# A change to a kernel

A Trainium2 kernel in Tile for eight cores. Each change is traced through the code before it is run; then its result is given, and at the end why.

## The inputs

From the reference program:

~~~python
kernel_name = 'mk_xattn_ffn_d1_seqx_r4_1ec210'
~~~

The reference program's inputs, by name, type and shape, before any split over the cores:

~~~text
x: bfloat16 [4, 512, 512]
ctx_512: bfloat16 [4, 1601, 128]
L0_xattn_Wq: bfloat16 [2048, 512]
L0_xattn_w_kc_q: bfloat16 [16, 128, 384]
L0_xattn_w_kc_kv: bfloat16 [16, 128, 128]
L0_xattn_W_qr: bfloat16 [16, 384, 64]
L0_xattn_W_kr: bfloat16 [16, 128, 64]
L0_xattn_Wo: bfloat16 [512, 2048]
L0_ffn_router_w: bfloat16 [512, 8]
L0_ffn_router_b: bfloat16 [8]
L0_ffn_expert_w: bfloat16 [8, 512, 512]
L0_ffn_expert_b: bfloat16 [8, 512]
L0_ffn_proj_w: bfloat16 [512, 512]
L0_ffn_proj_b: bfloat16 [512]
L0_ffn_norm_w: bfloat16 [512]
~~~

## The kernel

This version passes the check below. Parts that the changes do not touch are left out, as marked.

~~~python
from contextlib import ExitStack
import ml_dtypes
import numpy as np
import concourse.bass as bass
from concourse import mybir
from concourse.replica_groups import get_cc_xor_peer_info
BF = mybir.dt.bfloat16
F32 = mybir.dt.float32
U32 = mybir.dt.uint32
I32 = mybir.dt.int32
ACT = mybir.ActivationFunctionType
ALU = mybir.AluOpType
PSUM = bass.MemoryType.PSUM
H, KD, DC, CQ, R = 16, 128, 128, 384, 64
D, L, E = 512, 1601, 8
NT = 13
Z_MIN, Z_MAX = 1e-25, 1e30
LAST = L - 12 * 128
def input_shard_spec():
    return {}
def _tables():
    bf = ml_dtypes.bfloat16
    inv = (1.0 / 10000.0 ** (np.arange(0, CQ, 2, dtype=np.float32) / CQ)).astype(np.float32)
# ... lines 24 to 26 left out
    half = CQ // 2
    sgn = np.concatenate([sin[:, half:], -sin[:, :half]], axis=1)
    qt = np.stack([cos.T.reshape(128, 3, 512), sgn.T.reshape(128, 3, 512)], axis=2)
    inv = (1.0 / 10000.0 ** (np.arange(0, DC, 2, dtype=np.float32) / DC)).astype(np.float32)
    f = np.arange(NT * 128, dtype=np.float32)[:, None] * inv[None, :]
    sin = np.repeat(np.sin(f), 2, axis=-1)
    cos = np.repeat(np.cos(f), 2, axis=-1)
    ss = np.concatenate([-sin[:, : DC // 2], sin[:, DC // 2 :]], axis=1)
    head = np.stack([cos[:1536].reshape(128, 12, DC), ss[:1536].reshape(128, 12, DC)], axis=1)
# ... lines 36 to 41 left out
def _exact_path(tc, ins, outs, d):
# ... lines 43 to 46 left out
    with ExitStack() as st:
        c1 = st.enter_context(tc.tile_pool(name="xc", bufs=1))
        w = st.enter_context(tc.tile_pool(name="xw", bufs=1))
        ps = st.enter_context(tc.tile_pool(name="xps", bufs=2, space=PSUM))
        psc = st.enter_context(tc.tile_pool(name="xpsc", bufs=1, space=PSUM))
        def load(name, shape, src, dt=BF):
            t = c1.tile(shape, dt, name="x_" + name)
            nc.sync.dma_start(t[:], src)
            return t
        idb = load("idb", [128, 128], d["idb"][:, :])
        idf = load("idf", [128, 128], d["idf"][:, :], F32)
        iota = load("iota", [128, E], d["iota"][:, :], F32)
        ktab = load("ktab", [128, 2, NT, DC], d["ktab"][:, :, :, :])
# ... lines 60 to 62 left out
        rbb = load("rbb", [128, E], ins["L0_ffn_router_b"][:].unsqueeze(0).broadcast_to([128, E]))
        prb = load("prb", [128, D], ins["L0_ffn_proj_b"][:].unsqueeze(0).broadcast_to([128, D]))
        nwb = load("nwb", [128, D], ins["L0_ffn_norm_w"][:].unsqueeze(0).broadcast_to([128, D]))
# ... lines 66 to 75 left out
        def rstd(var, eps):
            ve = w.tile([128, 1], F32, name="x_ve")
            nc.vector.tensor_scalar(ve[:], var, eps, None, ALU.add)
            rs = w.tile([128, 1], F32, name="x_rs")
            nc.gpsimd.tensor_tensor(rs[:], ve[:], neghalf[:], ALU.pow)
            return rs
        def layernorm(src, dt, name):
            s6 = w.tile([128, 6], F32, name="x_s6")
            nc.vector.bn_stats(s6[:], src)
            mv = w.tile([128, 2], F32, name="x_mv")
            nc.vector.bn_aggr(mv[:], s6[:])
            rs = rstd(mv[:, 1:2], 1e-5)
            o = w.tile([128, D], dt, name=name)
            nc.vector.tensor_scalar(o[:], src, mv[:, 0:1], rs[:], ALU.subtract, ALU.mult)
# ... lines 90 to 101 left out
        with tc.For_i(0, 16, 1) as T:
            b = T // 4
            xt = w.tile([128, D], BF, name="x_xt")
            nc.sync.dma_start(xt[:], x_d[bass.ds(T * 128, 128), :])
            raw = w.tile([128, NT, DC], BF, name="x_raw")
            nc.sync.dma_start(
                raw[:, 0:12, :], ins["ctx_512"][bass.ds(b, 1), 0:1536, :].rearrange("b (p t) d -> p (b t) d", p=128)
            )
            nc.sync.dma_start(
                raw[0:LAST, 12, :], ins["ctx_512"][bass.ds(b, 1), 1536:L, :].rearrange("b l d -> (b l) d")
            )
            qt = w.tile([128, 3, 2, 128], BF, name="x_qt")
            nc.sync.dma_start(qt[:], d["qtab"][:, :, :, bass.ds((T % 4) * 128, 128)])
            xn = layernorm(xt[:], BF, "x_xn")
            xnT = transposed([xn[:, c * 128 : c * 128 + 128] for c in range(4)], idb, BF, "x_xnT")
            ra = w.tile([128, NT, DC], BF, name="x_ra")
            rb = w.tile([128, NT, DC], BF, name="x_rb")
            kv = w.tile([128, NT, DC], BF, name="x_kv")
            kvT = w.tile([128, NT * 128], BF, name="x_kvT")
            for p, t0, t1 in ((128, 0, 12), (LAST, 12, 13)):
                s = (slice(0, p), slice(t0, t1))
                nc.vector.tensor_tensor(ra[s], raw[s], ktab[0:p, 0, t0:t1, :], ALU.mult)
                nc.vector.tensor_tensor(
                    rb[0:p, t0:t1, 0:64], raw[0:p, t0:t1, 64:128], ktab[0:p, 1, t0:t1, 0:64], ALU.mult
                )
                nc.vector.tensor_tensor(
                    rb[0:p, t0:t1, 64:128], raw[0:p, t0:t1, 0:64], ktab[0:p, 1, t0:t1, 64:128], ALU.mult
                )
                nc.vector.tensor_tensor(kv[s], ra[s], rb[s], ALU.add)
            for t in range(NT):
                p = 128 if t < 12 else LAST
                pk = ps.tile([128, 128], BF, name="x_pk", tag="xp")
                nc.tensor.transpose(pk[:, 0:p], kv[0:p, t, :], idb[0:p, 0:p])
                nc.vector.tensor_copy(kvT[:, t * 128 : t * 128 + p], pk[:, 0:p])
            acc = w.tile([128, D], F32, name="x_acc")
            nc.gpsimd.tensor_copy(acc[:], xt[:])
            with tc.For_i(0, H, 1) as h:
                wq = w.tile([128, D], BF, name="x_wq")
                nc.sync.dma_start(wq[:], ins["L0_xattn_Wq"][bass.ds(h * 128, 128), :])
                wkq = w.tile([128, CQ], BF, name="x_wkq")
                nc.sync.dma_start(wkq[:], ins["L0_xattn_w_kc_q"][bass.ds(h, 1), :, :].rearrange("h k q -> (h k) q"))
                wr = w.tile([128, 2, 3 * R], BF, name="x_wr")
                wrv = ins["L0_xattn_W_qr"][bass.ds(h, 1), :, :].rearrange("h (p c) r -> p (h c r)", c=3)
# ... lines 145 to 147 left out
                wk = w.tile([128, R], BF, name="x_wk")
                nc.sync.dma_start(wk[:], ins["L0_xattn_W_kr"][bass.ds(h, 1), :, :].rearrange("h d r -> (h d) r"))
                wv = w.tile([128, DC], BF, name="x_wv")
                nc.sync.dma_start(wv[:], ins["L0_xattn_w_kc_kv"][bass.ds(h, 1), :, :].rearrange("h k d -> (h k) d"))
                wo = w.tile([128, 4, KD], BF, name="x_wo")
                nc.sync.dma_start(
                    wo[:], ins["L0_xattn_Wo"][:, bass.ds(h * 128, 128)].rearrange("(c p) k -> p c k", p=128)
                )
                wqT = transposed([wq[:, c * 128 : c * 128 + 128] for c in range(4)], idb, BF, "x_wqT")
                wkT = transposed([wk[:]], idb, BF, "x_wkT")
                wvT = transposed([wv[:]], idb, BF, "x_wvT")
                woT = transposed([wo[:, c, :] for c in range(4)], idb, BF, "x_woT")
                pq = ps.tile([128, 128], F32, name="x_pq", tag="xp")
                for c in range(4):
                    cs = slice(c * 128, c * 128 + 128)
                    nc.tensor.matmul(pq[:], wqT[:, cs], xnT[:, cs], start=c == 0, stop=c == 3)
                qT = w.tile([128, 128], BF, name="x_qT")
                nc.vector.tensor_copy(qT[:], pq[:])
                rp = w.tile([128, 3, 2, 128], BF, name="x_rp")
                for c in range(3):
                    pb = ps.tile([128, 128], F32, name="x_pb", tag="xp")
                    nc.tensor.matmul(pb[:], wkq[:, c::3], qT[:], start=True, stop=True)
                    qb = w.tile([128, 128], BF, name="x_qb")
                    nc.vector.tensor_copy(qb[:], pb[:])
                    nc.vector.tensor_tensor(
                        rp[:, c], qb[:].unsqueeze(1).broadcast_to([128, 2, 128]), qt[:, c], ALU.mult
                    )
                pr = ps.tile([128, 128], F32, name="x_pr", tag="xp")
                for n in range(6):
                    c, v = n // 2, n % 2
                    nc.tensor.matmul(pr[0:64], wr[:, v, c * R : c * R + R], rp[:, c, v], start=n == 0, stop=n == 5)
                qr = w.tile([128, 128], BF, name="x_qr")
                nc.vector.tensor_copy(qr[0:64], pr[0:64])
                pa = ps.tile([128, 128], F32, name="x_pa", tag="xp")
                nc.tensor.matmul(pa[:], wkT[0:64, 0:128], qr[0:64], start=True, stop=True)
                qa = w.tile([128, 128], BF, name="x_qa")
                nc.vector.tensor_copy(qa[:], pa[:])
                S = psc.tile([128, 2048], F32, name="x_S")
                for o in range(0, L, 512):
                    m = min(512, L - o)
                    nc.tensor.matmul(S[:, o : o + m], qa[:], kvT[:, o : o + m], start=True, stop=True)
# ... lines 189 to 196 left out
                nc.vector.tensor_scalar(Pn[:], P[:], rz[:], None, ALU.mult)
                PT = w.tile([128, NT, 128], BF, name="x_PT")
                for t in range(NT):
                    p = 128 if t < 12 else LAST
                    pp = ps.tile([128, 128], BF, name="x_pp", tag="xp")
                    nc.tensor.transpose(pp[0:p], Pn[:, t * 128 : t * 128 + p], idb[:])
                    nc.vector.tensor_copy(PT[0:p, t, :], pp[0:p])
                pc = ps.tile([128, 128], F32, name="x_pc", tag="xp")
                for t in range(NT):
                    p = 128 if t < 12 else LAST
                    nc.tensor.matmul(pc[:], kv[0:p, t, :], PT[0:p, t, :], start=t == 0, stop=t == NT - 1)
# ... lines 208 to 215 left out
                nc.vector.tensor_tensor(acc[:], acc[:], po[:], ALU.add)
# ... lines 217 to 224 left out
            nc.vector.tensor_tensor(lg[:], plg[:], rbb[:], ALU.add)
# ... lines 226 to 235 left out
            ds = w.tile([128, 1], F32, name="x_ds")
            nc.vector.tensor_scalar(ds[:], ed[:], 1.0, None, ALU.add)
            w1 = w.tile([128, 1], F32, name="x_w1")
            nc.vector.reciprocal(w1[:], ds[:])
            w2 = w.tile([128, 1], F32, name="x_w2")
            nc.vector.tensor_tensor(w2[:], ed[:], w1[:], ALU.mult)
            fw = w.tile([128, E], F32, name="x_fw")
            fw2 = w.tile([128, E], F32, name="x_fw2")
            nc.vector.tensor_scalar(fw[:], iota[:], i8f[:, 0:1], w1[:], ALU.is_equal, ALU.mult)
            nc.vector.tensor_scalar(fw2[:], iota[:], i8f[:, 1:2], w2[:], ALU.is_equal, ALU.mult)
            nc.vector.tensor_tensor(fw[:], fw[:], fw2[:], ALU.add)
            cb = w.tile([128, D], F32, name="x_cb")
            nc.gpsimd.memset(cb[:], 0.0)
            for e in range(E):
# ... lines 250 to 255 left out
                nc.vector.scalar_tensor_tensor(cb[:], sl[:], fw[:, e : e + 1], cb[:], ALU.mult, ALU.add)
            cbb = w.tile([128, D], BF, name="x_cbb")
            nc.vector.tensor_copy(cbb[:], cb[:])
            cbT = transposed([cbb[:, c * 128 : c * 128 + 128] for c in range(4)], idb, BF, "x_cbT")
# ... lines 260 to 263 left out
            nc.vector.tensor_tensor(y[:], py[:], xn2[:], ALU.add)
            nc.vector.tensor_tensor(y[:], y[:], prb[:], ALU.add)
# ... lines 266 to 269 left out
            nc.vector.tensor_scalar(ms[:], ss[:], 1.0 / D, None, ALU.mult)
            rr = rstd(ms[:], 1e-6)
            nc.vector.tensor_tensor(y[:], y[:], nwb[:], ALU.mult)
            o = w.tile([128, D], BF, name="x_o")
            nc.vector.scalar_tensor_tensor(o[:], y[:], rr[:], acc[:], ALU.mult, ALU.add)
            nc.sync.dma_start(out_d[bass.ds(T * 128, 128), :], o[:])
def kernel(tc, ins, outs):
    nc = tc.nc
    qt_np, kt_np, sel_np = _tables()
    qtab_d = nc.inline_tensor(qt_np, name="qtab")
    ktab_d = nc.inline_tensor(kt_np, name="ktab")
    sel_d = nc.inline_tensor(sel_np, name="bsel")
    idb_d = nc.inline_tensor(np.eye(128).astype(ml_dtypes.bfloat16), name="idb")
    idf_d = nc.inline_tensor(np.eye(128).astype(np.float32), name="idf")
    iota_d = nc.inline_tensor(np.tile(np.arange(E, dtype=np.float32), (128, 1)), name="iota")
    x_d = ins["x"][:, :, :].flatten_outer_dims()
    ctx_d = ins["ctx_512"]
    wq_d = ins["L0_xattn_Wq"]
    wkcq_d = ins["L0_xattn_w_kc_q"]
    wkckv_d = ins["L0_xattn_w_kc_kv"]
    wqr_v = ins["L0_xattn_W_qr"][:, :, :].rearrange("h (p c) r -> p h (c r)", c=3)
    wkr_d = ins["L0_xattn_W_kr"]
    wo_d = ins["L0_xattn_Wo"]
    ovw = outs[0][:, :, :].flatten_outer_dims().rearrange("(r t p) f -> t p r f", t=2, p=128)
    pid = nc.sync.partition_id()
    batch = pid // 2
    top = ExitStack()
    with top:
        const = top.enter_context(tc.tile_pool(name="const", bufs=1))
        work = top.enter_context(tc.tile_pool(name="work", bufs=2))
        pbuf = top.enter_context(tc.tile_pool(name="pbuf", bufs=2))
        ff = top.enter_context(tc.tile_pool(name="ff", bufs=1))
        at = top.enter_context(tc.tile_pool(name="at", bufs=2))
        stS = ExitStack()
        psS = stS.enter_context(tc.tile_pool(name="psS", bufs=2, space=PSUM, side="right"))
        psO = top.enter_context(tc.tile_pool(name="psO", bufs=2, space=PSUM))
        phP = ExitStack()
        psP = phP.enter_context(tc.tile_pool(name="psP", bufs=2, space=PSUM))
        pp = phP.enter_context(tc.tile_pool(name="pp", bufs=1))
        pw = phP.enter_context(tc.tile_pool(name="pw", bufs=2))
        x_t = const.tile([128, 2, D], BF, name="x_t")
        nc.sync.dma_start(x_t[:], x_d[bass.ds(pid * 256, 256), :].rearrange("(t p) n -> p t n", p=128))
        idb = const.tile([128, 128], BF, name="idb_t")
        nc.sync.dma_start(idb[:], idb_d[:, :])
        wkr = pp.tile([128, H, R], BF, name="wkr")
# ... lines 315 to 351 stand in the diff
        load_r(3)
        woT = const.tile([128, H, D], BF, name="woT")
        for g in range(4):
            nc.sync.dma_start_transpose(woT[:, 4 * g : 4 * g + 4, :], wo_d[:, g * 512 : g * 512 + 512])
        ew = ff.tile([128, E, 4, D], BF, name="ew")
        for e in range(E):
            nc.sync.dma_start(ew[:, e], ins["L0_ffn_expert_w"][e, :, :].rearrange("(c p) f -> p c f", p=128))
        pwt = ff.tile([128, 4, D], BF, name="pwt")
        nc.sync.dma_start(pwt[:], ins["L0_ffn_proj_w"][:, :].rearrange("(c p) f -> p c f", p=128))
        sel = ff.tile([128, E, 128], BF, name="sel")
        nc.sync.dma_start(sel[:], sel_d[:, :, :])
        eb = ff.tile([128, D], BF, name="eb")
        nc.gpsimd.memset(eb[:], 0.0)
        nc.sync.dma_start(eb[0:E], ins["L0_ffn_expert_b"][:, :])
        rwb = ff.tile([128, 4, E], BF, name="rwb")
        nc.sync.dma_start(rwb[:], ins["L0_ffn_router_w"][:, :].rearrange("(c p) e -> p c e", p=128))
        rbb = ff.tile([128, E], BF, name="rbb")
        nc.sync.dma_start(rbb[:], ins["L0_ffn_router_b"][:].unsqueeze(0).broadcast_to([128, E]))
        prb = ff.tile([128, D], BF, name="prb")
        nc.sync.dma_start(prb[:], ins["L0_ffn_proj_b"][:].unsqueeze(0).broadcast_to([128, D]))
        nwb = ff.tile([128, D], BF, name="nwb")
        nc.sync.dma_start(nwb[:], ins["L0_ffn_norm_w"][:].unsqueeze(0).broadcast_to([128, D]))
        iota = ff.tile([128, E], F32, name="iota_t")
        nc.sync.dma_start(iota[:], iota_d[:, :])
        neghalf = const.tile([128, 2], F32, name="neghalf")
        nc.gpsimd.memset(neghalf[:], -0.5)
        ones = const.tile([128, 128], BF, name="ones")
        nc.gpsimd.memset(ones[:], 1.0)
        econst = const.tile([128, 1], F32, name="econst")
        nc.gpsimd.memset(econst[:], float(np.e))
        warm = const.tile([128, 1], F32, name="warm")
        nc.scalar.activation(warm[:], neghalf[:, 0:1], ACT.Exp)
        def rstd_of(var_ap, eps, n, tag):
            ve = work.tile([128, n], F32, name=tag + "_ve")
            nc.vector.tensor_scalar(ve[:], var_ap, eps, None, ALU.add)
            rs = work.tile([128, n], F32, name=tag + "_rs")
            nc.gpsimd.tensor_tensor(rs[:], ve[:], neghalf[:, 0:n], ALU.pow)
            return rs
        xn = pp.tile([128, 2, D], BF, name="xn")
        mv = work.tile([128, 2, 2], F32, name="mv1")
        for t in range(2):
            st = work.tile([128, 6], F32, name="st1")
            nc.vector.bn_stats(st[:], x_t[:, t, :])
            nc.vector.bn_aggr(mv[:, t, :], st[:])
        xnT = pp.tile([128, 4, 256], BF, name="xnT")
        for t in range(2):
            rs1 = rstd_of(mv[:, t, 1:2], 1e-5, 1, f"ln1{t}")
            nc.vector.tensor_scalar(xn[:, t, :], x_t[:, t, :], mv[:, t, 0:1], rs1[:], ALU.subtract, ALU.mult)
            pxt = psO.tile([128, 4, 128], BF, name="pxt", tag="O")
            for cc in range(4):
                nc.tensor.transpose(pxt[:, cc, :], xn[:, t, cc * 128 : cc * 128 + 128], idb[:])
            dst = xnT[:, :, t * 128 : t * 128 + 128]
            if t == 0:
                nc.scalar.copy(dst, pxt[:])
            else:
                nc.vector.tensor_copy(dst, pxt[:])
        kv = const.tile([128, NT, 130], BF, name="kv")
# ... lines 409 to 451 stand in the diff
                        nc.tensor.matmul(
                            pq[:, i, :],
                            wqT[g][:, cc, (i0 + i) * 128 : (i0 + i) * 128 + 128],
                            xnT[:, cc, :],
                            start=cc == 0,
                            stop=cc == 3,
                        )
                if g == 0 or i0 == 0:
                    nc.scalar.copy(qTs[g][:, i0 : i0 + 2], pq[:])
# ... lines 461 to 472 stand in the diff
                        nc.tensor.matmul(
                            pb[:, i, :], wkcq[g][:, i0 + i, c::3], qTs[g][:, i0 + i, :], start=True, stop=True
                        )
                    qb = pw.tile([128, 2, 256], BF, name="qb", bufs=3)
                    if g == 1 and c == 1:
# ... lines 478 to 516 stand in the diff
            pa = [pbank(2) for _ in range(2)]
            for j in range(2):
                for s in range(2):
                    nc.tensor.matmul(
                        pa[s][:, j, :],
                        wkrT[64 * s : 64 * s + 64, 2 * g + j, :],
                        qr[64 * s : 64 * s + 64, j, :],
                        start=True,
                        stop=True,
                    )
            for s in range(2):
                dst = qa[g][:, :, s : s + 3 : 2, :].rearrange("p t h q -> p h t q")
                src = pa[s][:].rearrange("p h (t q) -> p h t q", t=2)
                if s == 0:
                    nc.scalar.copy(dst, src)
                else:
# ... lines 533 to 544 stand in the diff
                if gi < 6:
                    for k in range(2):
                        lt = 2 * gi + k
                        nc.tensor.matmul(S[:, k, :], kvT[:, lt * 128 : lt * 128 + 128], mov, start=True, stop=True)
                    nc.scalar.activation(P[:, 2 * gi : 2 * gi + 2, :], S[:], ACT.Exp)
                else:
                    nc.tensor.matmul(S[0:LAST, 0, :], kvT[:, 1536:L], mov, start=True, stop=True)
# ... lines 552 to 558 stand in the diff
                O = psO.tile([128, 2, 129], F32, name="O", tag="O")
                for s in range(2):
                    i = 2 * jj + s
                    for lt in range(NT):
                        p = 128 if lt < 12 else LAST
                        nc.tensor.matmul(
                            O[:, s, :],
                            P[0:p, lt, i * 128 : i * 128 + 128],
                            kv[0:p, lt, 0:129],
                            start=lt == 0,
                            stop=lt == NT - 1,
                        )
                        n += 1
                        if n % 9 == 0:
                            yield
                rz = rzall[:, 4 * u + 2 * jj : 4 * u + 2 * jj + 2]
                nc.vector.reciprocal(rz, O[:, :, 128])
                nc.vector.tensor_tensor(
                    ctxn[:, 2 * jj : 2 * jj + 2, :],
                    O[:, :, 0:128],
                    rz.unsqueeze(2).broadcast_to([128, 2, 128]),
                    ALU.mult,
                )
            yield
            pt = psO.tile([128, 512], BF, name="pt", tag="O")
            for i in range(4):
                nc.tensor.transpose(pt[:, i * 128 : i * 128 + 128], ctxn[:, i, :], idb[:])
            cT = at.tile([128, 4, 128], BF, name="cT")
            nc.vector.tensor_copy(cT[:].rearrange("p a b -> p (a b)"), pt[:])
# ... lines 588 to 594 stand in the diff
            lTs[u] = lT
# ... lines 596 to 608 stand in the diff
        everys = []
        def ffn_pre(t):
            x1 = aw.tile([128, D], F32, name="x1")
            nc.vector.tensor_tensor(x1[:], ao[t][:], x_t[:, t, :], ALU.add)
            st = work.tile([128, 6], F32, name="st2")
            nc.vector.bn_stats(st[:], x1[:])
            mv2 = work.tile([128, 2], F32, name="mv2")
            nc.vector.bn_aggr(mv2[:], st[:])
            rs = rstd_of(mv2[:, 1:2], 1e-5, 1, "ln2")
            xh = aw.tile([128, D], BF, name="xh")
            nc.vector.tensor_scalar(xh[:], x1[:], mv2[:, 0:1], rs[:], ALU.subtract, ALU.mult)
            px = psA.tile([128, 2, 4, 128], BF, name="px", tag=f"A{t}")
            for c in range(4):
                nc.tensor.transpose(px[:, 0, c, :], xh[:, c * 128 : c * 128 + 128], idb[:])
            xn2 = aw.tile([128, D], F32, name="xn2")
            nc.vector.tensor_scalar(xn2[:], x1[:], mv2[:, 0:1], rs[:], ALU.subtract, ALU.mult)
            xl = aw.tile([128, D], BF, name="xl")
            nc.vector.tensor_tensor(xl[:], xn2[:], xh[:], ALU.subtract)
            for c in range(4):
                nc.tensor.transpose(px[:, 1, c, :], xl[:, c * 128 : c * 128 + 128], idb[:])
            xT = aw.tile([128, 2, 4, 128], BF, name="xT")
            nc.vector.tensor_copy(xT[:], px[:])
            xn2b = aw.tile([128, D], F32, name="xn2b")
            nc.gpsimd.tensor_tensor(xn2b[:], xn2[:], prb[:], ALU.add)
            plg = psA.tile([128, E], F32, name="plg", tag=f"A{t}")
            for n in range(8):
                nc.tensor.matmul(plg[:], xT[:, n // 4, n % 4, :], rwb[:, n % 4, :], start=n == 0, stop=n == 7)
            lg = work.tile([128, E], F32, name="lg")
            nc.vector.tensor_tensor(lg[:], plg[:], rbb[:], ALU.add)
            m8 = work.tile([128, 8], F32, name="m8")
            nc.vector.max(m8[:], lg[:])
            i8 = work.tile([128, 8], U32, name="i8")
            nc.vector.max_index(i8[:], m8[:], lg[:])
            dd = work.tile([128, 1], F32, name="dd")
            nc.vector.tensor_tensor(dd[:], m8[:, 1:2], m8[:, 0:1], ALU.subtract)
            ed = work.tile([128, 1], F32, name="ed")
            nc.gpsimd.tensor_tensor(ed[:], econst[:], dd[:], ALU.pow)
# ... lines 646 to 648 left out
            ds = work.tile([128, 1], F32, name="ds")
            nc.vector.tensor_scalar(ds[:], ed[:], 1.0, None, ALU.add)
            nc.vector.reciprocal(w[:, 0:1], ds[:])
            nc.vector.tensor_tensor(w[:, 1:2], ed[:], w[:, 0:1], ALU.mult)
# ... lines 653 to 655 left out
            nc.vector.tensor_scalar(fw1[:], iota[:], i8f[:, 0:1], w[:, 0:1], ALU.is_equal, ALU.mult)
            nc.vector.tensor_scalar(fw2[:], iota[:], i8f[:, 1:2], w[:, 1:2], ALU.is_equal, ALU.mult)
            nc.vector.tensor_tensor(fw, fw1[:], fw2[:], ALU.add)
            pw_ = psA.tile([128, 128], BF, name="pw_", tag=f"A{t}")
            nc.tensor.transpose(pw_[:], fwp[t][:], idb[:])
# ... lines 661 to 669 left out
        def ffn_main(t, cc):
# ... lines 671 to 674 left out
            for e0 in range(0, E, 2):
                for k in range(2):
                    e = e0 + k
                    ph = psF[0].tile([128, 4, 128], F32, name="ph", tag="F")
                    for f in range(4):
                        fs = slice(f * 128, f * 128 + 128)
# ... lines 681 to 690 left out
                    sl = aw.tile([128, 4, 128], BF, name="sl", bufs=6)
# ... lines 692 to 696 left out
                    sw = aw.tile([128, 4, 128], BF, name="sw", bufs=3)
                    nc.vector.tensor_tensor(
                        sw[:], sl[:], fwB[:, e, :].unsqueeze(1).broadcast_to([128, 4, 128]), ALU.mult
# ... lines 700 to 702 left out
                    else:
                        nacc = aw.tile([128, 4, 128], BF, name="acc", bufs=3)
                        nc.vector.tensor_tensor(nacc[:], sw[:], acc[:], ALU.add)
# ... lines 706 to 709 left out
            halves = [slice(0, D // 2), slice(D // 2, D)]
# ... lines 711 to 714 left out
            for k, hs in enumerate(halves):
                if k == 0:
                    po = psA.tile([128, D // 2], F32, name="po", tag=f"A{t}")
                else:
                    po = psO.tile([128, D // 2], F32, name="po", tag="O")
                for c in range(4):
                    nc.tensor.matmul(po[:], acc[:, c, :], pwt[:, c, hs], start=c == 0, stop=c == 3)
                nc.vector.tensor_tensor(y[:, hs], po[:], xn2b[:, hs], ALU.add)
                nc.scalar.activation(sq[:, hs], y[:, hs], ACT.Square, accum_out=ss[k][:])
                if k == 0:
                    se = work.tile([128, 1], F32, name="se")
                    nc.vector.tensor_scalar(se[:], ss[0][:], 1e-6 * D, None, ALU.add)
            rr = work.tile([128, 1], F32, name="rr")
            if last:
                sa = work.tile([128, 1], F32, name="sa")
                last_act.append(nc.scalar.activation(sa[:], ss[1][:], ACT.Sqrt, bias=se[:]))
                nc.vector.reciprocal(rr[:], sa[:])
            else:
                sa = work.tile([128, 1], F32, name="sa")
                nc.gpsimd.tensor_tensor(sa[:], ss[1][:], se[:], ALU.add)
                nc.gpsimd.tensor_tensor(rr[:], sa[:], neghalf[:, 0:1], ALU.pow)
            for hs in halves:
                nc.vector.tensor_tensor(yw[:, hs], y[:, hs], nws[:, hs], ALU.mult)
            if last:
                pieces = [(hs, 0, everys[1 + k], cc.sems[1 + k]) for k, hs in enumerate(halves)]
            else:
                pieces = [(slice(0, D), 32, everys[0], cc.sems[0])]
            mines = []
            for n, (hs, extra, ev, sem) in enumerate(pieces):
                w = hs.stop - hs.start
                mine = aw.tile([128, w + extra], BF, name=f"mine{t}{n}", bufs=1)
                mines.append(mine)
                if extra:
                    okl = work.tile([128, 32], F32, name="okl")
                    nc.vector.tensor_scalar(okl[:], rzall[:], 1.0 / Z_MAX, None, ALU.is_ge)
                    nc.vector.scalar_tensor_tensor(mine[:, w:], rzall[:], 1.0 / Z_MIN, okl[:], ALU.is_le, ALU.mult)
                nc.vector.scalar_tensor_tensor(mine[:, 0:w], yw[:, hs], rr[:], x1[:, hs], ALU.mult, ALU.add)
            for arm in tc.SwitchCoreId([mybir.EngineType.Pool], n=128):
                r = arm.logical % 8
                if r == 0:
                    incs = sum(
                        get_cc_xor_peer_info(arm.logical + k, k, node_id_4=arm.node_id_4).peer_dma_mask.bit_count()
                        for k in range(1, 8)
                    )
                    cc.wait_entry_barrier(synchronizes=[ev[:] for _, _, ev, _ in pieces])
                    for mine, (_, _, ev, sem) in zip(mines, pieces):
                        nc.gpsimd.tensor_copy(ev[:, 0, :], mine[:])
                        cc.wait_inc(sem, incs, acquire=[ev[:]])
                else:
                    peer = get_cc_xor_peer_info(arm.logical, r, node_id_4=arm.node_id_4)
                    for mine, (_, _, ev, sem) in zip(mines, pieces):
                        cc.remote_dma(
                            ev[:, r, :],
                            mine[:],
                            remote_sem=sem,
                            pid=peer.peer_pid,
                            routing_id=peer.peer_routing_id,
                            dma_engine_mask=peer.peer_dma_mask,
                        )
            for hs, _, ev, _ in pieces:
                nc.sync.dma_start(ovw[t][:, :, hs], ev[:, :, 0 : hs.stop - hs.start])
        def drain(*gens):
# ... lines 777 to 790 stand in the diff
                    yield from stage1(g + 1)
                yield from stage3(g)
                if g < 3:
                    yield from stage2(g + 1)
        def attention():
            tails = iter(())
            for u in range(8):
                for P in scores(u):
                    next(tails, None)
                    yield u
                drain(tails)
                tails = pv(u, P)
            stS.close()
            psF.append(top.enter_context(tc.tile_pool(name="psF", bufs=4, space=PSUM, side="right", reuse_waits="tile")))
            drain(tails)
            yield 8
        qs = qpieces()
        pending = []
        wo_next = 0
# ... lines 810 to 816 stand in the diff
                    next(qs)
                except StopIteration:
                    open_p = False
                    phP.close()
                    psA = top.enter_context(tc.tile_pool(name="psA", bufs=1, space=PSUM, reuse_waits="tile"))
                    ao = [psA.tile([128, 512], F32, name="ao0", tag="A0"), None]
                    aw = top.enter_context(tc.tile_pool(name="aw", bufs=2, reuse_waits="tile"))
                    nws = aw.tile([128, D], F32, name="nws", bufs=1)
                    nc.gpsimd.tensor_scalar(nws[:], nwb[:], float(D) ** 0.5, None, ALU.mult)
                    for n, w in enumerate((D + 32, D // 2, D // 2)):
                        ev = aw.tile([128, 8, w], BF, name=f"every{n}", bufs=1)
                        nc.gpsimd.memset(ev[:], 1.0)
                        everys.append(ev)
                    fwp = [aw.tile([128, 128], BF, name=f"fwp{t}", bufs=1) for t in range(2)]
                    for t in range(2):
                        nc.gpsimd.memset(fwp[t][:], 0.0)
                    peb = psA.tile([128, 4, 128], BF, name="peb", tag="A1")
                    for c in range(4):
                        nc.tensor.transpose(peb[:, c, :], eb[:, c * 128 : c * 128 + 128], idb[:])
                    ebT = aw.tile([128, 4, E], F32, name="ebT", bufs=1)
                    nc.vector.tensor_copy(ebT[:], peb[:, :, 0:E])
                    ao[1] = psA.tile([128, 512], F32, name="ao1", tag="A1")
            if open_p:
                pass
            elif wo_next in lTs:
                wo(wo_next)
                wo_next += 1
        while wo_next < 8:
            wo(wo_next)
            wo_next += 1
        groups = [list(range(8))]
        with tc.collective(replica_groups=groups, shared_outs=[ev[:] for ev in everys], sems=3) as cc:
            ffn_main(0, cc)
            ffn_main(1, cc)
        pf = psO.tile([128, 8, 32], F32, name="pf", tag="O")
        nc.tensor.matmul(pf[:], ones[:], everys[0][:, :, D : D + 32], start=True, stop=True)
        nok = work.tile([128, 1], F32, name="nok")
# ... lines 854 to 864 left out
    with tc.If(unsafe > 0):
        _exact_path(tc, ins, outs, dict(qtab=qtab_d, ktab=ktab_d, sel=sel_d, idb=idb_d, idf=idf_d, iota=iota_d))
~~~

## The check

Each version is built for the chip and then run in the instruction-level simulator with its race detector on. The run must end, and the outputs must be finite and agree with the reference within bounds. A version can fail by a data race, a semaphore race, a deadlock, NaN or inf, wrong values, a read of memory that it has not written, or a refusal by the build. The simulator fills memory that was never written with NaN and refuses most reads of bytes that still belong to an earlier tile. Tile gives a tile its slot at its first write; tiles of one tag take their slots in the order in which the code first writes them, while other ready work may be reordered; a deadlock over slots is found when the kernel is built. The race detector takes semaphore waits and drains, with what follows from them, as order. Queue order serves between TensorE's matmuls and transposes, except in the row-tile case below; on another engine it does not order a compute instruction's write after an earlier compute instruction's read, whatever the distance. It also counts as data races, when nothing orders them, two engines on one PSUM bank and 32-partition quadrant, reads included; two matmuls from different row tiles of one tiling mode into one bank and quadrant; and two Pool instructions in which different Q7 cores both read or both write the same 16 partitions, the cores being counted from each operand's start partition. A wait on an engine's compute instruction covers its earlier compute instructions. Most reads of SBUF or PSUM bytes last written under another tensor's name are refused, padding included.

## Change 1, to the kernel above

~~~diff
--- before.py
+++ after.py
@@ -315,37 +315,48 @@
         qtab = pp.tile([128, 3, 2, 256], BF, name="qtab_t")
         kv_raw = pp.tile([128, NT, DC], BF, name="kv_raw")
         ktab = pp.tile([128, 2, NT, DC], BF, name="ktab_t")
-        wqT, wkcq, wqr, wqrR = {}, {}, {}, {}
+        wqT, wkcq, wqr = {}, {}, {}
         def load_q(g):
             load_wq(g)
             load_wk(g)
-        def load_wq(g):
-            wqT[g] = pp.tile([128, 4, 512], BF, name="wqT", bufs=3)
-            nc.sync.dma_start_transpose(wqT[g][:], wq_d[g * 512 : (g + 1) * 512, :])
-        def load_wk(g):
-            wkcq[g] = pp.tile([128, 4, CQ], BF, name="wkcq", bufs=3)
-            nc.sync.dma_start(wkcq[g][:], wkcq_d[g * 4 : g * 4 + 4, :, :].rearrange("h k q -> k h q"))
-        def load_r(g):
-            wqr[g] = pp.tile([128, 4, 3 * R], BF, name="wqr", bufs=3)
-            nc.sync.dma_start(wqr[g][:], wqr_v[:, 4 * g : 4 * g + 4, :])
-        def rot(g):
-            wqrR[g] = pp.tile([128, 4, 3 * R], BF, name="wqrR", bufs=1)
-            src = wqr_v[:, 4 * g : 4 * g + 4, :]
-            nc.sync.dma_start(wqrR[g][0:64], src[64:128])
-            nc.sync.dma_start(wqrR[g][64:128], src[0:64])
-        load_q(0)
-        nc.sync.dma_start(qtab[:], qtab_d[:, :, :, bass.ds((pid % 2) * 256, 256)])
-        load_r(0)
-        rot(0)
+        def load_wq(g, a=0, b=4):
+            if a == 0:
+                wqT[g] = pp.tile([128, 4, 512], BF, name="wqT", bufs=3)
+            nc.sync.dma_start_transpose(
+                wqT[g][:, :, a * 128 : b * 128], wq_d[g * 512 + a * 128 : g * 512 + b * 128, :]
+            )
+        def load_wk(g, a=0, b=4):
+            if a == 0:
+                wkcq[g] = pp.tile([128, 4, CQ], BF, name="wkcq", bufs=3)
+            nc.sync.dma_start(wkcq[g][:, a:b], wkcq_d[g * 4 + a : g * 4 + b, :, :].rearrange("h k q -> k h q"))
+        def load_r(g, a=0, b=4):
+            if a == 0:
+                wqr[g] = pp.tile([128, 4, 3 * R], BF, name="wqr", bufs=3)
+            nc.sync.dma_start(wqr[g][:, a:b], wqr_v[:, 4 * g + a : 4 * g + b, :])
+        def load_wkr(a, b):
+            nc.sync.dma_start(wkr[:, a:b], wkr_d[a:b, :, :].rearrange("h d r -> d h r"))
+        load_wq(0, 0, 2)
+        load_wk(0, 0, 2)
         nc.sync.dma_start(
             kv_raw[:, 0:12, :], ctx_d[bass.ds(batch, 1), 0:1536, :].rearrange("b (p t) d -> p (b t) d", p=128)
         )
+        nc.sync.dma_start(ktab[:, :, 0:8], ktab_d[:, :, 0:8, :])
+        nc.sync.dma_start(qtab[:], qtab_d[:, :, :, bass.ds((pid % 2) * 256, 256)])
+        load_r(0, 0, 2)
+        wqrR = pp.tile([128, 2, 3 * R], BF, name="wqrR")
+        nc.sync.dma_start(wqrR[0:64], wqr_v[64:128, 0:2, :])
+        nc.sync.dma_start(wqrR[64:128], wqr_v[0:64, 0:2, :])
+        load_wkr(0, 4)
+        nc.sync.dma_start(ktab[:, :, 8:13], ktab_d[:, :, 8:13, :])
         nc.sync.dma_start(kv_raw[0:LAST, 12, :], ctx_d[bass.ds(batch, 1), 1536:L, :].rearrange("b l d -> (b l) d"))
-        nc.sync.dma_start(ktab[:], ktab_d[:, :, :, :])
-        nc.sync.dma_start(wkr[:], wkr_d[:, :, :].rearrange("h d r -> d h r"))
-        for g in range(1, 3):
-            load_q(g)
-            load_r(g)
+        load_wq(0, 2, 4)
+        load_wk(0, 2, 4)
+        load_r(0, 2, 4)
+        load_q(1)
+        load_wkr(4, 16)
+        load_r(1)
+        load_q(2)
+        load_r(2)
         wkvT = const.tile([128, H * KD], BF, name="wkvT")
         nc.sync.dma_start_transpose(wkvT[:], wkckv_d[:, :, :].flatten_outer_dims())
         load_q(3)
@@ -409,43 +420,43 @@
         nc.gpsimd.memset(kv[:, :, 128:130], 1.0)
         kvT = const.tile([128, NT * 128], BF, name="kvT")
         wkrT = pp.tile([128, 8, 128], BF, name="wkrT")
-        def kv_rope():
-            ra = pp.tile([128, NT, DC], BF, name="ra")
-            rb = pp.tile([128, NT, DC], BF, name="rb")
-            for p, t0, t1 in ((128, 0, 8), (128, 8, 12), (LAST, 12, 13)):
-                s = (slice(0, p), slice(t0, t1))
-                eng = nc.vector if t1 < 12 else nc.gpsimd
-                eng.tensor_tensor(ra[s], kv_raw[s], ktab[0:p, 0, t0:t1, :], ALU.mult)
-                eng.tensor_tensor(
-                    rb[0:p, t0:t1, 0:64], kv_raw[0:p, t0:t1, 64:128], ktab[0:p, 1, t0:t1, 0:64], ALU.mult
-                )
-                eng.tensor_tensor(
-                    rb[0:p, t0:t1, 64:128], kv_raw[0:p, t0:t1, 0:64], ktab[0:p, 1, t0:t1, 64:128], ALU.mult
-                )
-                eng.tensor_tensor(kv[0:p, t0:t1, 0:128], ra[s], rb[s], ALU.add)
-        def kv_tr():
-            for t0, t1 in ((0, 8), (8, 13)):
-                pk = psO.tile([128, 1024], BF, name="pk", tag="O")
-                n = 0
-                for t in range(t0, t1):
-                    p = 128 if t < 12 else LAST
-                    nc.tensor.transpose(pk[:, n : n + p], kv[0:p, t, 0:128], idb[0:p, 0:p])
-                    n += p
-                nc.scalar.copy(kvT[:, t0 * 128 : t0 * 128 + n], pk[:, 0:n])
-        def wkr_prep():
+        ra = pp.tile([128, NT, DC], BF, name="ra")
+        rb = pp.tile([128, NT, DC], BF, name="rb")
+        def kv_rope(eng, p, t0, t1):
+            s = (slice(0, p), slice(t0, t1))
+            eng.tensor_tensor(ra[s], kv_raw[s], ktab[0:p, 0, t0:t1, :], ALU.mult)
+            eng.tensor_tensor(
+                rb[0:p, t0:t1, 0:64], kv_raw[0:p, t0:t1, 64:128], ktab[0:p, 1, t0:t1, 0:64], ALU.mult
+            )
+            eng.tensor_tensor(
+                rb[0:p, t0:t1, 64:128], kv_raw[0:p, t0:t1, 0:64], ktab[0:p, 1, t0:t1, 64:128], ALU.mult
+            )
+            eng.tensor_tensor(kv[0:p, t0:t1, 0:128], ra[s], rb[s], ALU.add)
+        def kv_tr(t0, t1):
             pk = psO.tile([128, 1024], BF, name="pk", tag="O")
-            for j in range(8):
+            n = 0
+            for t in range(t0, t1):
+                p = 128 if t < 12 else LAST
+                nc.tensor.transpose(pk[:, n : n + p], kv[0:p, t, 0:128], idb[0:p, 0:p])
+                n += p
+            nc.scalar.copy(kvT[:, t0 * 128 : t0 * 128 + n], pk[:, 0:n])
+        def wkr_prep(j0, j1):
+            pk = psO.tile([128, 1024], BF, name="pk", tag="O")
+            for j in range(j0, j1):
                 nc.tensor.transpose(
                     pk[:, j * 128 : j * 128 + 128], wkr[:, 2 * j : 2 * j + 2, :].rearrange("p a b -> p (a b)"), idb[:]
                 )
-            nc.scalar.copy(wkrT[:].rearrange("p a b -> p (a b)"), pk[:])
-        qa = [const.tile([128, 2, 4, 128], BF, name=f"qa{g}") for g in range(4)]
+            nc.scalar.copy(
+                wkrT[:, j0:j1].rearrange("p a b -> p (a b)"), pk[:, j0 * 128 : j1 * 128]
+            )
+        qa = [const.tile([128, 2, 2, 2, 128] if g == 0 else [128, 2, 4, 128], BF, name=f"qa{g}") for g in range(4)]
         qTs, rps, qbs = {}, {}, {}
         def pbank(n):
             return psP.tile([128, n, 256], F32, name="pq", tag="P")
-        def stage1(g):
-            qTs[g] = pw.tile([128, 4, 256], BF, name="qT")
-            for i0 in range(0, 4, 2):
+        def stage1(g, heads=(0, 2)):
+            if heads[0] == 0:
+                qTs[g] = pw.tile([128, 4, 256], BF, name="qT")
+            for i0 in heads:
                 pq = pbank(2)
                 for i in range(2):
                     for cc in range(4):
@@ -461,12 +472,14 @@
                 else:
                     nc.vector.tensor_copy(qTs[g][:, i0 : i0 + 2], pq[:])
                 yield
-        def stage2(g):
-            if g == 0:
-                rps[g] = [pw.tile([128, 2, 4, 256], BF, name="rp0", bufs=3) for _ in range(3)]
+        def stage2(g, heads=(0, 2)):
+            first = g == 0 and heads[0] == 0
+            if first:
+                rp0 = [pw.tile([128, 2, 2, 256], BF, name="rp0", bufs=3) for _ in range(3)]
+                rps["first"] = rp0
             else:
-                rps[g] = [pw.tile([128, 1, 4, 256], BF, name="rp", bufs=4) for _ in range(3)]
-            for i0 in range(0, 4, 2):
+                rps[g] = [pw.tile([128, 4, 256], BF, name="rp", bufs=6) for _ in range(3)]
+            for i0 in heads:
                 for c in range(3):
                     pb = pbank(2)
                     for i in range(2):
@@ -478,39 +491,62 @@
                         nc.vector.tensor_copy(qb[:], pb[:])
                     else:
                         nc.scalar.copy(qb[:], pb[:])
-                    if g > 0:
+                    if not first:
                         rc = pw.tile([128, 2, 256], BF, name="rc", bufs=2)
                         rs = pw.tile([128, 2, 256], BF, name="rs", bufs=2)
                         tab = qtab[:, c].unsqueeze(2).broadcast_to([128, 2, 2, 256])
                         nc.vector.tensor_tensor(rc[:], qb[:], tab[:, 0], ALU.mult)
                         nc.vector.tensor_tensor(rs[64:128], qb[0:64], tab[0:64, 1], ALU.mult)
                         nc.vector.tensor_tensor(rs[0:64], qb[64:128], tab[64:128, 1], ALU.mult)
-                        nc.gpsimd.tensor_tensor(rps[g][c][:, 0, i0 : i0 + 2], rc[:], rs[:], ALU.add)
+                        nc.gpsimd.tensor_tensor(rps[g][c][:, i0 : i0 + 2], rc[:], rs[:], ALU.add)
                         yield
                         continue
                     nc.vector.tensor_tensor(
-                        rps[g][c][:, :, i0 : i0 + 2],
+                        rp0[c][:],
                         qb[:].unsqueeze(1).broadcast_to([128, 2, 2, 256]),
                         qtab[:, c].unsqueeze(2).broadcast_to([128, 2, 2, 256]),
                         ALU.mult,
                     )
                     yield
+        def q_r(pr, g, j):
+            first = g == 0 and j == 0
+            n = 0
+            for c in range(3):
+                for w in range(2 if first else 1):
+                    for s in range(2):
+                        i = 2 * j + s
+                        wt = wqrR if w else wqr[g]
+                        nc.tensor.matmul(
+                            pr[64 * s : 64 * s + 64],
+                            wt[:, i, c * R : c * R + R],
+                            rps["first"][c][:, w, i, :] if first else rps[g][c][:, i, :],
+                            start=n == 0,
+                            stop=n == (5 if first else 2),
+                            tile_position=(0, 64 * s),
+                        )
+                    n += 1
+        def stage3_pair(j):
+            pr = pbank(1)
+            q_r(pr[:, 0, :], 0, j)
+            qr = pw.tile([128, 256], BF, name="qr0", bufs=1)
+            nc.vector.tensor_copy(qr[:], pr[:, 0, :])
+            yield
+            pa = [pbank(1) for _ in range(2)]
+            for s in range(2):
+                nc.tensor.matmul(
+                    pa[s][:, 0, :],
+                    wkrT[64 * s : 64 * s + 64, j, :],
+                    qr[64 * s : 64 * s + 64, :],
+                    start=True,
+                    stop=True,
+                )
+            for s, eng in enumerate((nc.scalar.copy, nc.vector.tensor_copy)):
+                eng(qa[0][:, j, :, s, :], pa[s][:, 0, :].rearrange("p (t q) -> p t q", t=2))
+            yield
         def stage3(g):
             pr = pbank(2)
             for j in range(2):
-                n = 0
-                for c in range(3):
-                    for w, wt in enumerate((wqr, wqrR) if g == 0 else (wqr,)):
-                        for s in range(2):
-                            nc.tensor.matmul(
-                                pr[64 * s : 64 * s + 64, j, :],
-                                wt[g][:, 2 * j + s, c * R : c * R + R],
-                                rps[g][c][:, w, 2 * j + s, :],
-                                start=n == 0,
-                                stop=n == (5 if g == 0 else 2),
-                                tile_position=(0, 64 * s),
-                            )
-                        n += 1
+                q_r(pr[:, j, :], g, j)
             qr = pw.tile([128, 2, 256], BF, name="qr")
             nc.vector.tensor_copy(qr[:], pr[:])
             yield
@@ -533,12 +569,16 @@
                     nc.vector.tensor_copy(dst, src)
             yield
         ao = [None, None]
-        UNITS = [(0, 0), (1, 0), (0, 1), (0, 2), (0, 3), (1, 1), (1, 2), (1, 3)]
+        UNITS = []
+        for j in range(2):
+            UNITS.append(([(t, 2 * j + s) for t in range(2) for s in range(2)], qa[0][:, j]))
+        for t in range(2):
+            for g in range(1, 4):
+                UNITS.append(([(t, 4 * g + i) for i in range(4)], qa[g][:, t].unsqueeze(1)))
         lTs = {}
         rzall = const.tile([128, 32], F32, name="rzall")
         def scores(u):
-            t, g = UNITS[u]
-            mov = qa[g][:, t].rearrange("p h q -> p (h q)")
+            mov = UNITS[u][1].rearrange("p a b q -> p (a b q)")
             P = pbuf.tile([128, NT, 512], BF, name="P")
             for gi in range(7):
                 S = psS.tile([128, 2, 512], F32, name="S", tag="S")
@@ -552,7 +592,7 @@
                     nc.scalar.activation(P[0:LAST, 12, :], S[0:LAST, 0, :], ACT.Exp)
                 yield P
         def pv(u, P):
-            t, g = UNITS[u]
+            blocks = UNITS[u][0]
             ctxn = at.tile([128, 4, 128], BF, name="ctxn")
             n = 0
             for jj in range(2):
@@ -588,7 +628,7 @@
             yield
             pl = psO.tile([128, 4, 128], F32, name="pl", tag="O")
             for i in range(4):
-                h = 4 * g + i
+                h = blocks[i][1]
                 nc.tensor.matmul(pl[:, i, :], wkvT[:, h * 128 : h * 128 + 128], cT[:, i, :], start=True, stop=True)
             lT = at.tile([128, 4, 128], BF, name="lT", bufs=8)
             nc.vector.tensor_copy(lT[:], pl[:])
@@ -596,13 +636,12 @@
             yield
         wo_done = [0, 0]
         def wo(u):
-            t, g = UNITS[u]
-            for i in range(4):
-                h = 4 * g + i
+            for i, (t, h) in enumerate(UNITS[u][0]):
                 nc.tensor.matmul(ao[t][:], lTs[u][:, i, :], woT[:, h, :], start=wo_done[t] == 0, stop=wo_done[t] == 15)
                 wo_done[t] += 1
-            if wo_done[t] == 16:
-                ffn_pre(t)
+            for t in sorted({t for t, _ in UNITS[u][0]}):
+                if wo_done[t] == 16:
+                    ffn_pre(t)
         st_ = {}
         psF = []
         last_act = []
@@ -777,14 +816,21 @@
             for gen in gens:
                 for _ in gen:
                     pass
-        drain(stage1(0))
-        drain(stage2(0))
-        kv_rope()
-        wkr_prep()
-        kv_tr()
-        drain(stage3(0))
+        drain(stage1(0, (0,)))
+        kv_rope(nc.vector, 128, 0, 8)
+        drain(stage2(0, (0,)))
+        kv_tr(0, 8)
+        wkr_prep(0, 2)
+        drain(stage3_pair(0))
+        kv_rope(nc.vector, 128, 8, 12)
+        kv_rope(nc.gpsimd, LAST, 12, 13)
+        kv_tr(8, 13)
         def qpieces():
+            yield from stage1(0, (2,))
+            yield from stage2(0, (2,))
             yield from stage1(1)
+            yield from stage3_pair(1)
+            wkr_prep(2, 8)
             yield from stage2(1)
             for g in range(1, 4):
                 if g < 3:
@@ -810,7 +856,7 @@
         open_p = True
         due = 0.0
         for u in attention():
-            due += 1.2
+            due += 1.3
             while open_p and due >= 1:
                 due -= 1
                 try:
~~~

### Trace

**Step 1. Hunks in order.**
- Loads: `load_wq`, `load_wk`, `load_r` take head ranges `a:b`. `load_wkr` splits `wkr`, and `ktab` is split 0:8 and 8:13. `wqrR` becomes one tile `[128, 2, 3R]` for heads 0 and 1.
- Prep: `kv_rope`, `kv_tr` and `wkr_prep` take ranges, the last two still using psO tag "O". `qa[0]` becomes `[128, 2, 2, 2, 128]`.
- `stage1` and `stage2` take `heads`. `rp0` becomes `[128, 2, 2, 256]`, and `rp` becomes `[128, 4, 256]` with bufs=6.
- `q_r` and `stage3_pair` are new, with tag "P" (2 slots) and `qr0` (1 slot).
- `UNITS` now holds block lists and a moving operand. `scores`, `pv` and `wo` follow it.
- The startup order changes, `qpieces` gains pieces, and the pace goes from 1.2 to 1.3.

**Step 2. Are the split loads complete before their readers?** `load_wq(0, 0, 2)` creates `wqT[0]` and fills columns 0:256 of each chunk. `stage1(0, (0,))` reads `(i0 + i) * 128` for heads 0 and 1, so columns 0:256. `load_wq(0, 2, 4)` fills 256:512 without a new tile, because `if a == 0` is false. `wkcq` and `wqr` follow the same pattern. `wkr` heads 0:4 feed `wkr_prep(0, 2)`, which reads `wkr[:, 2 * j : 2 * j + 2]` for j = 0, 1; heads 4:16 feed `wkr_prep(2, 8)`. `ktab` 0:8 precedes the first rope, and 8:13 covers the other two. All the transposing DMAs are on `nc.sync`, one stream, so the corruption the Trainium skill's DMA page gives for two transposing streams does not arise.

**Step 3. Are the rope operands right for heads 0 and 1?** `rp0[c][:]` is `[128, 2, 2, 256]`, with dimension 1 choosing the cos or sgn table and dimension 2 the head. `q_r` with `first` reads `rps["first"][c][:, w, i, :]`, i = 0, 1, against `wqr[0]` or `wqrR[:, i]`. That gives n = 0..5 with stop at 5, three chunks times two tables. `wqrR[0:64]` comes from source rows 64:128 and the other half from 0:64, matching the old rotation.

For heads 2 and 3, `first` is false, so `rps[0]` gets three `rp` tiles, and only `i0 = 2` is written. `q_r(..., 0, 1)` reads i = 2, 3. The unwritten heads 0:2 of these tiles have no reader.

**Step 4. Do PSUM slots and row tiles hold in `stage3_pair`?** `pr` takes one of two "P" slots and is copied to `qr0`. The two `pa` tiles then need both slots, and the copy that frees `pr` is emitted before `pa[1]`'s matmul. The K=64 matmuls start at rows 0 and 64, so they are different row tiles; they write `pa[0]` and `pa[1]`, each padded to its own bank. The PSUM page's conflict needs one shared bank, which is absent. `qr0` with one slot is reused only after pair 0's matmuls, which come earlier in the code.

**Step 5. Can `wkr_prep(2, 8)` lock the "O" slots?** It runs inside one `next(qs)`, possibly while a `pv` tile `O` is half filled. That leaves the second slot for `pk`; its previous tile's readers were emitted earlier. `pk` is written and copied without a yield between. No cycle forms. Its copy reads `pk` columns 256:1024, all of them written by j = 2..7.

**Step 6. Do the new unit layouts agree?** `eng(qa[0][:, j, :, s, :], ...)` stores (t, s, q); the blocks are listed t outer, s inner, so column block i is `blocks[i]`. For g = 1..3, `qa[g][:, t].unsqueeze(1)` gives `[128, 1, 4, 128]`, flattened to 512. `wo` counts `wo_done[t]`: units 0 and 1 give each t four heads, then three units of four reach 16. For t = 0 this falls at unit 4, for t = 1 at unit 7. Thus `ffn_pre` fires once for each.

**Step 7. Is each `qa` written before the unit that reads it?** Emission is driven by `due += 1.3` per yield of `attention`, with one `next(qs)` per whole unit of `due`. `scores` yields once per `gi`, so 7 times per unit. Unit u's first matmuls are emitted after 7u yields and their pulls.

The pieces, by cumulative pull count:
- `stage1(0, (2,))` 1; `stage2(0, (2,))` 4; `stage1(1)` 6; `stage3_pair(1)` 8; `stage2(1)` 14.
- g = 1: `stage1(2)` 16; `stage3(1)` 18; `stage2(2)` 24.
- g = 2: `stage1(3)` 26; `stage3(2)` 28; `stage2(3)` 34.
- g = 3: `stage3(3)` 36.

In each `stage3` the `qa` copies lie after the first yield, hence in the last pull of that piece.

Comparison by unit:
- Unit 1 reads `qa[0][:, 1]`, needing pull 8. After 7 yields 9.1 gives 9 pulls. Enough.
- Unit 2 reads `qa[1]`, needing 18. After 14 yields 18.2 gives 18. Just enough.
- Unit 3 is `UNITS[3]`, that is t = 0, g = 2, reading `qa[2]`, needing 28. After 21 yields 27.3 gives 27. One short.
- Unit 4 reads `qa[3]`, needing 36. After 28 yields 36.4 gives 36. Enough.

**Step 8. Is the count for unit 3 firm?** In the earlier version the same method gives pull 22 for `stage3(2)` against 25 pulls at 21 yields, and 30 for `stage3(3)` against 33 at 28, so the counting agrees with code that passes. The six added pieces (1 + 3 + 2) move 22 to 28, while the pace only moves 25.2 to 27.3. No float rounding bridges 27.3 to 28.

At pull 27 `stage3(2)` has just done `nc.vector.tensor_copy(qr[:], pr[:])` and yielded. `attention` then resumes with u = 3, `gi = 0`, and emits `nc.tensor.matmul(S[:, k, :], kvT[...], mov, ...)` for lt 0 and 1 with `mov` from `qa[2][:, 0]`. No instruction has yet written `qa[2]`, a const tile of its own name. The copies come one pull later, after this read in program order, so the dependency tracker would see a read followed by a write and nothing making the read wait for the value.

**Step 9. Weighing.** The loads, slots, row tiles and layouts close. The pacing does not: the first score group of unit 3 reads `qa[2]` before any write, on every schedule. The memory is unwritten at that point, so the expected first failure is an unwritten read. NaN spreading through `S` and the exponential would be its consequence, and a refusal by the builder of a tile read before its first write is the less likely form. The forecast is a failure by reading memory never written.

Verdict before the run: it reads memory that it has not written, or goes out of bounds (chance of passing: 4 in 100).

### Result

The version read memory that it had not written, or went out of bounds.

~~~text
concourse.bass_interp.WorkerFailure: Worker process crashed during simulation: 1 (exit code 1), 2 (exit code 1), 3 (exit code 1), 4 (exit code 1), 5 (exit code 1), 6 (exit code 1), 7 (exit code 1), 8 (exit code 1)
Worker 1 raised RuntimeError: Attempt to read data for sbuf tensor qa2_251 (id: 56) accessed memory that's uninitialized
(The other workers' errors are in this exception's `raised`, and on stderr.)
~~~

## Trying a fix

Steps 7 and 8 already found this: `qa2_251` in the message is `qa[2]`, which the first score matmuls of unit 3 read after 21 yields and 27 pulls, while its copies are emitted in pull 28. The repair tried here supplies that pull before unit 3 by the pace alone, so the pace must be at least 28 / 21.

~~~diff
--- before.py
+++ after.py
@@ -857,5 +857,5 @@
         due = 0.0
         for u in attention():
-            due += 1.3
+            due += 1.35
             while open_p and due >= 1:
                 due -= 1
~~~

At 1.35 the pulls after 7, 14, 21 and 28 yields are 9, 18, 28 and 37, against needs of 8, 18, 28 and 36, so every `qa` copy precedes its reader. Pull 37 closes `phP` just before unit 4; the original closed it during unit 3. No tile or slot count grows. The remaining risk is a value or race fault in the split loads or `stage3_pair`, hidden by the early stop; the recount of tables, heads and accumulation found none. Chance of passing: 88 in 100.

The patched version passed the check.

The run confirms that 1.35 puts the write of `qa[2]` before unit 3 and that the split loads, `stage3_pair` and the new layouts pass together; it was not run on a chip. The patch cures the fault by supplying the missing pull. It gives up only the change's pace of 1.3, so the pieces are spread over fewer yields. Listing both t units of group 1 before group 2 in `UNITS` is another place, not run.

## Why change 1 failed

Tile orders conflicting accesses as the code issues them, so a copy traced after a read of the bytes it writes can only follow that read; it cannot feed it. The rule comes from the code and the message. Before the change, three spare pulls at this read put the write first. A chip would be harmed too (not run): the code gives unit 3's first scores an operand that is not the query data, whatever the SBUF then holds.

The trace in hindsight. The forecast was right, by the real cause. Step 7 decided it and step 8 confirmed it; their counts hold. The earlier kernel needed 12, 22 and 30 pulls for `qa[1]` to `qa[3]`. Its `UNITS` used `qa[0]` in units 0 and 1, then first read `qa[1]` in unit 2, `qa[2]` in unit 3 and `qa[3]` in unit 4, with 16, 25 and 31 pulls made.

The result settles step 9's doubt about form: the simulator refused the read, not the builder. The patched version shares the loads, slots and layouts that steps 2 to 6 closed.

To carry over. When pieces are added to a generator that is pulled at a paced rate between other emissions, recount for every consumer the pulls made before its first read against the pull that writes its operand.
